# adaLN transformer block with ALiBi attention and a top-4 mixture of experts

A Trainium2 kernel in raw Bass, and a series of changes to it. Each change is traced through the code, then its result is given.

Each engine runs its own program and is ordered against the others only by semaphore counts. PE first forms 23 groups (weight transposes, modulations, projections) in PSUM banks; pe_group counts them, and act_evac or dve_evac say when a bank is empty. The attention loop takes 16 heads as a pipeline: in one step DVE finds row maxima two heads ahead from `ps_max` plus bias_t, ACT turns scores into probabilities, PE sums them with the values, and SP moves q and k rows through DRAM into four slots. Q and k are split into three bf16 parts by ACT, DVE and Pool, and stored by `store_qk` before `load_qk` reads them. After attention, router tables drive up to 47 expert tiles, whose rows are gathered and scattered by Pool and summed by DVE.

## The inputs

The reference program's inputs, by name, type and shape:

~~~text
L0_attn_x: float32 [1, 1024, 256]
L0_attn_Wq: float32 [256, 256]
L0_attn_bq: float32 [256]
L0_attn_Wk: float32 [256, 256]
L0_attn_bk: float32 [256]
L0_attn_Wv: float32 [256, 256]
L0_attn_bv: float32 [256]
L0_attn_Wo: float32 [256, 256]
L0_attn_bo: float32 [256]
L0_attn_slopes: float32 [16]
L0_ffn_router_w: float32 [16, 256]
L0_ffn_expert_bias: float32 [16]
L0_ffn_gate_proj: float32 [16, 256, 224]
L0_ffn_up_proj: float32 [16, 256, 224]
L0_ffn_down_proj: float32 [16, 224, 256]
L0_c: float32 [1, 256]
L0_wmod: float32 [256, 1536]
~~~

## The kernel

This version passes the check below. Parts that the changes do not touch are left out, as marked.

~~~python
from contextlib import ExitStack
import numpy as np
import concourse.bass as bass
from concourse import mybir
F32 = mybir.dt.float32
BF16 = mybir.dt.bfloat16
U32 = mybir.dt.uint32
I32 = mybir.dt.int32
ALU = mybir.AluOpType
ACT = mybir.ActivationFunctionType
AX_X = mybir.AxisListType.X
P = 128
T = 1024
NT = T // P
E = 256
KE = E // P
H = 16
D = E // H
VW = D + 1
CH = 512
NCH = T // CH
TC = CH // P
LN_EPS = 1e-5
GATE_MIN = 0.25
HT = P // D
Q_PARTS = (0, 1, 2, 0, 1, 0)
K_PARTS = (0, 0, 0, 1, 1, 2)
R_QK = 6 * D
R_AL = 6 * TC
R_M = 3
R_ALL = R_QK + R_AL + R_M
W_DIST = T + (NT - 1) * P
DIST0 = (NT - 1) * P
SLOTS = 4
NX = 16
TOPK = 4
INTER = 224
IH = INTER // 2
NTAB = 48
MAX_TILES = (T * TOPK + NX * (P - 1)) // P
def host_constants():
    def bf16_bits(a):
        return (np.ascontiguousarray(a, np.float32).view(np.uint32) >> 16).astype(np.uint16)
# ... lines 44 to 71 left out
def on_partitions(ap, n):
    return bass.AP(ap.tensor, ap.offset, [[0, n]] + [list(a) for a in ap.ap])
def adaln_block(nc, a, out):
    with ExitStack() as ctx:
        def sb(name, shape, dt=F32):
            return ctx.enter_context(nc.sbuf_tensor(name, shape, dt))
        def sem(name):
            return ctx.enter_context(nc.semaphore(name))
        def dram(name, shape, dt):
            return nc.dram_tensor(name, shape, dt, kind="Internal").ap()
# ... lines 82 to 91 left out
        def carver(flat):
            used = [0]
            def carve(shape, dt=F32):
                n = int(np.prod(shape[1:])) * (1 if dt in (F32, U32, I32) else 2) // (1 if dt in (F32, U32, I32) else 4)
                v = flat[0:shape[0], used[0]:used[0] + n]
                used[0] += n
                assert used[0] <= flat.shape[1]
                v = v if dt == F32 else v.bitcast(dt)
                names = "abcdef"[:len(shape) - 1]
                return v.rearrange(f"p ({' '.join(names)}) -> p {' '.join(names)}",
                                   **{c: m for c, m in zip(names[1:], shape[2:])}) if len(shape) > 2 else v
            return carve
# ... lines 104 to 209 left out
        ps = ctx.enter_context(nc.psum_tensor("ps", [P, 8, CH], F32))
# ... lines 211 to 240 left out
        pool_chain = sem("pool_chain")
        raw_mod = sem("raw_mod")
        qk_first = sem("qk_first")
        qk_rest = sem("qk_rest")
        qk_second = sem("qk_second")
        qk_split = sem("qk_split")
        qk_stored = [sem(f"qk_stored{n}") for n in range(3)]
        al_done = sem("al_done")
        al_stored = sem("al_stored")
        v_done = sem("v_done")
        st_in = [sem(f"st_in{s}") for s in range(SLOTS)]
        al_ld = [sem(f"al_ld{s}") for s in range(SLOTS)]
        v_init = sem("v_init")
        slope_cp = sem("slope_cp")
        bias_t_done = sem("bias_t_done")
        bias_d_done = sem("bias_d_done")
        v_staged = sem("v_staged")
        max_ready = sem("max_ready")
        max_used = sem("max_used")
        negm_done = sem("negm_done")
        mT_ready = sem("mT_ready")
        m_chain = sem("m_chain")
# ... lines 263 to 317 left out
        N_GROUPS = 23
        emptied_by = (["dve"] * 3 + ["act", "dve"] * 2 + ["act"] * 16)
        bank_of = [0, 1, 2, 3, 4, 5, 6, 7, 2, 3, 4, 5, 6, 2, 3, 4, 5, 6, 2, 3, 4, 5, 6]
        def count(group, engine):
            return sum(e == engine for e in emptied_by[:group + 1])
        def wait_emptied(eng, group):
            s = dve_evac if emptied_by[group] == "dve" else act_evac
            eng.wait_ge(s, count(group, emptied_by[group]))
        def settle(eng):
            eng.sem_inc(settled, 1)
        def at(i, c, per=SLOTS, k=1):
            return k * (4 * i + c)
        def is0(i):
            return isinstance(i, int) and i == 0
        def steps(eng, step):
            for c in (-2, -1, 0):
                step(0, c)
            with eng.Fori(0, 3) as i:
                for c in range(1, 1 + SLOTS):
                    step(i, c)
            for c in (1, 2, 3):
                step(3, c)
        def tiles(eng, tile, first, last):
            for k in range(first, 8):
                tile(0, k)
            with eng.Fori(2, MAX_TILES // 4) as i:
                for c in range(4):
                    tile(i, c)
            for k in range(MAX_TILES // 4 * 4, last):
                tile(MAX_TILES // 4, k - MAX_TILES // 4 * 4)
        def kind(i, c):
            if isinstance(i, int):
                h = 4 * i + c
                return h + 2 < H, 0 <= h + 1 < H, h >= 0, h >= 1
            return True, True, True, True
        @block.sync
        def _(sp):
# ... lines 355 to 359 left out
            def load_w(n):
                w = a[("Wq", "Wk", "Wv", "Wo")[n]]
                sp.dma_start(w_raw[:, n], w.rearrange("(k p) e -> p k e", p=P)).then_inc(w_in[n], 16)
# ... lines 363 to 365 left out
            sp.dma_start(wmod[:, :, 2 * E:], wm[:, :, 2 * E:]).then_inc(wmod_in[1], 16)
            sp.dma_start(dist[:], a["dist"]).then_inc(dist_in, 16)
            load_w(2)
            load_w(3)
            sp.dma_start(rw_raw, a["router_w"]).then_inc(router_in, 16)
            sp.dma_start(q_st[R_QK:R_QK + R_AL], a["query_rows"].bitcast(BF16).unsqueeze(1).broadcast_to([R_AL, SLOTS, T])).then_inc(rows_in, 16)
            sp.dma_start(k_st[R_QK + R_AL:R_ALL].rearrange("p c s n -> p (c s) n"),
                         a["one_rows"].bitcast(BF16).unsqueeze(1).broadcast_to([R_M, NCH * SLOTS, T])).then_inc(rows_in, 16)
            def store_qk(n):
                f, first, last = ((0, 0, 2), (0, 2, HT), (1, 0, HT))[n]
                p0, p1 = D * first, D * last
                for w, rows in enumerate((q_rows, k_rows)):
                    sp.wait_ge(qk_split, 4 * f + 2 * w + 2)
                    g = 0
                    for k in (3, 2, 1):
                        src = (qk_part[p0:p1, w, f, 0:k, :] if w == 0 else
                               qk_part[p0:p1, w, f, 3 - k:4 - k, :].broadcast_to([p1 - p0, k, T]))
                        sp.dma_start(rows[g:g + k, P * f + p0:P * f + p1, :].rearrange("g r t -> r g t"),
                                     src).then_inc(qk_stored[n], 16)
                        g += k
            def load_qk(i, c):
                s, h = c % SLOTS, at(i, c)
                sp.dma_start(q_st[0:R_QK, s, :], q_rows[:, bass.ds(h * D, D), :]).then_inc(st_in[s], 16)
                for ch in range(NCH):
                    sp.dma_start(k_st[0:R_QK, ch, s, :], k_rows[:, bass.ds(h * D, D), :]).then_inc(st_in[s], 16)
            def load_al(i, c):
                s, h = c % SLOTS, at(i, c)
                for ch in range(NCH):
                    sp.dma_start(k_st[R_QK:R_QK + R_AL, ch, s, :], al_rows[:, bass.ds(h * NT + ch * TC, TC), :]).then_inc(al_ld[s], 16)
            store_qk(0)
            sp.wait_ge(qk_stored[0], 16 * 6)
            load_qk(0, 0)
            load_qk(0, 1)
            store_qk(1)
            sp.wait_ge(al_done, 1)
            sp.wait_ge(sign_done, 1)
            sp.dma_start(al_rows.rearrange("g r n -> r g n"), al_part[:]).then_inc(al_stored, 16)
            sp.wait_ge(al_stored, 16)
            load_al(0, 0)
            load_al(0, 1)
            sp.wait_ge(qk_stored[1], 16 * 6)
            def step(i, c):
                _, rows, _, _ = kind(i, c)
                if not isinstance(i, int) or 2 <= 4 * i + c + 3 < H:
                    if not isinstance(i, int) or 4 * i + c >= 1:
                        sp.wait_ge(st_ready, at(i, c, k=NT))
                    load_qk(i, c + 3)
                    load_al(i, c + 3)
                if rows:
                    g = c + 1
                    sp.wait_ge(m_evac, at(i, g) + 1)
                    sp.dma_start(m_rows[at(i, g)].rearrange("r i x -> (r i) x"), m_row[:]).then_inc(m_stored, 16)
                    sp.wait_ge(m_stored, at(i, g, k=16) + 16)
                    sp.dma_start(q_st[R_QK + R_AL:R_ALL, g % SLOTS, :],
                                 m_rows[at(i, g)].rearrange("r i x -> r (i x)")).then_inc(m_in, 16)
                if is0(i) and c == 0:
                    store_qk(2)
                    sp.wait_ge(qk_stored[2], 16 * 6)
            steps(sp, step)
            for hf in range(NCH):
                sp.wait_ge(xn_done, TC * hf + TC)
                sp.dma_start(xn_rows.rearrange("(t p) e -> p t e", p=P)[:, TC * hf:TC * hf + TC, :],
                             xn[:, TC * hf:TC * hf + TC, :]).then_inc(xn_stored, 16)
            for s in range(4):
# ... lines 430 to 440 left out
        def _(act):
# ... lines 442 to 451 left out
            for ch in range(NCH):
                g = XT + KE * ch
                act.wait_ge(pe_group, g + 1)
                act.activation(hT[:, 0, CH * ch:CH * ch + CH], ps[:, bank_of[g], :], ACT.Identity,
                               bias=modc[:, 0, 0:1], scale=modc[:, 1, 0:1]).then_inc(act_evac, 1)
            def evac_qk(n, g, w, f, ch):
                act.wait_ge(pe_group, g + 1)
                if n >= 2:
                    act.wait_ge(qk_rest, n - 1)
                bias = q_bias_s[:, f:f + 1] if w == 0 else qk_bias[:, 1, f:f + 1]
                act.activation(qk_f[:, n % 2], ps[:, bank_of[g], :], ACT.Identity, bias=bias,
                               scale=D ** -0.5 if w == 0 else 1.0).then_inc(act_evac, 1)
                act.wait_ge(act_evac, count(g, "act"))
                act.copy(qk_part[:, w, f, 0, CH * ch:CH * ch + CH], qk_f[:, n % 2]).then_inc(qk_first, 1)
            def second_part(n, w, f, ch):
                act.wait_ge(qk_rest, n + 1)
                act.copy(qk_part[:, w, f, 1, CH * ch:CH * ch + CH], qk_r[:, n % 2]).then_inc(qk_second, 1)
            def make_bias_t(i, c, third):
                if not (isinstance(i, int) and 4 * i + c < 2):
                    act.wait_ge(max_used, at(i, c - 1, k=16))
                settle(act)
                w = W_DIST // 3
                act.activation(bias_t[:, c % 2, w * third:w * third + w], dist[:, w * third:w * third + w], ACT.Identity,
                               scale=slopes[:, bass.ds(at(i, c), 1)]).then_inc(bias_t_done, 1)
            act.wait_ge(consts_in, 16 * 4)
            act.wait_ge(q_bias_done, 1)
            for n in range(4):
                evac_qk(n, Q0 + n, n // 2, 0, n % 2)
            act.wait_ge(dist_in, 16)
            act.wait_ge(slopes_in, 16)
            for h in range(2):
                for third in range(3):
                    make_bias_t(0, h, third)
            act.activation(table_call[:], table_call[:], ACT.Exp)
            for w in range(2, 4):
                act.wait_ge(pe_group, WV + w - 1)
                act.copy(wT[:, w].rearrange("p k f -> p (k f)"), ps[:, bank_of[WV + w - 2], :]).then_inc(act_evac, 1)
            act.wait_ge(pe_group, MODB + 1)
            act.copy(modc[:, 2:4, :].rearrange("p m k -> p (m k)"), ps[:, bank_of[MODB], 0:2 * KE]).then_inc(raw_mod, 1)
            act.copy(rwT[:].rearrange("p k n -> p (k n)"), ps[:, bank_of[MODB], 32:32 + KE * NX]).then_inc(act_evac, 1)
            act.wait_ge(pe_group, GATE + 1)
            act.copy(gates[:].rearrange("p g e -> p (g e)"), ps[:, bank_of[GATE], :]).then_inc(act_evac, 1)
            for g in range(4):
                act.wait_ge(pe_group, V0 + g + 1)
                act.copy(v_all[:, 2 * g:2 * g + 2, :].rearrange("p t e -> p (t e)"), ps[:, bank_of[V0 + g], :]).then_inc(act_evac, 1)
            for n in range(4, 8):
                evac_qk(n, Q1 + n - 4, (n - 4) // 2, 1, n % 2)
# ... lines 499 to 503 left out
            def step(i, c):
                _, rows, probabilities, output = kind(i, c)
                for j in range(NT):
                    if probabilities:
                        first = is0(i) and c == 0
                        act.wait_ge(st_ready, at(i, c, k=NT) + j + 1)
                        if not first or j >= 4:
                            act.wait_ge(pv_done, at(i, c, k=4) + (j - 4) // 2 + 1)
                        act.activation(probs[:, j % 4, :], ps_st[j % 2].rearrange("p b n -> p (b n)"),
                                       ACT.Exp).then_inc(exp_done, 1)
                    if output and j == 1:
                        evac_o(i, c - 1)
                    if j in (3, 5, 7) and (not isinstance(i, int) or 0 <= 4 * i + c and 4 * i + c + 3 < H):
                        make_bias_t(i, c + 3, (j - 3) // 2)
                    if rows and j == 4:
                        evac_rows(i, c + 1)
            def evac_o(i, c):
                act.wait_ge(pv_done, at(i, c, k=4) + 4)
                if not (is0(i) and c == 0):
                    act.wait_ge(ot_ready, at(i, c) + 1)
                act.copy(o_sb[:], ps_o).then_inc(o_evac, 1)
            def evac_rows(i, g):
                act.wait_ge(mT_ready, at(i, g) + 1)
                if not (is0(i) and g == 0):
                    act.wait_ge(m_stored, at(i, g, k=16))
                act.copy(m_row[:], ps_misc[0:R_M * NT, 256:256 + P]).then_inc(m_evac, 1)
# ... lines 530 to 540 left out
            for g in range(4):
                hf, k = g // KE, g % KE
                act.wait_ge(xnT_ready, g + 1)
                act.activation(hT[:, k, CH * hf:CH * hf + CH], ps[:, 4 + g, :], ACT.Identity,
                               bias=modc[:, 2, k:k + 1], scale=modc[:, 3, k:k + 1]).then_inc(xnT_evac, 1)
            act.wait_ge(top_shift, 1)
            act.activation(top_e, top_w, ACT.Exp).then_inc(top_exp, 1)
            def tile(i, c):
# ... lines 549 to 559 left out
                if k is None or k + 1 < MAX_TILES:
# ... lines 561 to 563 left out
                    act.activation(xT[:, (c + 1) % 2, 0, :], ps[:, 0, 0:P], ACT.Identity,
                                   bias=modc[:, 2, 0:1], scale=modc[:, 3, 0:1]).then_inc(xT_act, 1)
            tiles(act, tile, -1, MAX_TILES + 1)
        @block.gpsimd
        def _(pool):
            pool.dma_start(al_sign[:], a["alibi_sign"]).then_inc(sign_in, 16)
            pool.dma_start(slope_hc[:], bass.AP(a["slopes"].tensor, a["slopes"].offset, [[1, H], [0, NT], [1, 1]])).then_inc(sign_in, 16)
            pool.dma_start(slopes[:], on_partitions(a["slopes"], P)).then_inc(slopes_in, 16)
            for n, b in enumerate(("bq", "bk")):
                pool.dma_start(qk_bias[:, n, :], a[b].rearrange("(k p) -> p k", p=P), allow_slow_non_contiguous=True).then_inc(consts_in, 16)
            pool.dma_start(v_bias[:], on_partitions(a["bv"], P)).then_inc(consts_in, 16)
            pool.dma_start(o_bias[:], on_partitions(a["bo"], P)).then_inc(consts_in, 16)
            pool.dma_start(x_bias[:], on_partitions(a["expert_bias"], P)).then_inc(late_in, 16)
            pool.dma_start(triangle[:].rearrange("p a b -> p (a b)"), a["triangle"].bitcast(BF16)).then_inc(late_in, 16)
            pool.dma_start(route[:], a["route"]).then_inc(late_in, 16)
            pool.memset(v_st[:], 0.0).then_inc(v_init, 1)
            pool.wait_ge(v_init, 1)
            pool.memset(v_st[:, :, :, D:D + 1], 1.0).then_inc(v_init, 1)
            def make_bias_d(i, c):
                s = c % 2
                if not (isinstance(i, int) and 4 * i + c < 2):
                    pool.wait_ge(bias_d_done, at(i, c) - 1)
                pool.tensor_copy(slope_now[:, s, :], slopes[:, bass.ds(at(i, c), 1)]).then_inc(slope_cp, 1)
                pool.wait_ge(slope_cp, at(i, c) + 1)
                if not isinstance(i, int) or 4 * i + c >= SLOTS:
                    pool.wait_ge(st_ready, at(i, c - 3, k=NT))
                settle(pool)
                pool.tensor_scalar(bias_d[:, c % SLOTS, :], dist[:, DIST0:DIST0 + P], slope_now[:, s, :], None,
                                   ALU.mult).then_inc(bias_d_done, 1)
            def stage_v(i, c):
                if not isinstance(i, int) or 4 * i + c >= 2:
                    pool.wait_ge(pv_done, at(i, c - 1, k=4))
                pool.tensor_copy(v_st[:, c % 2, :, 0:D], v_all[:, :, bass.ds(at(i, c, k=D), D)]).then_inc(v_staged, 1)
            chain = [0]
            def link(ins):
                chain[0] += 1
                ins.then_inc(pool_chain, 1)
                pool.wait_ge(pool_chain, chain[0])
            pool.wait_ge(al_in, 16)
# ... lines 603 to 606 left out
            def third_part(n, w, f, ch):
                pool.wait_ge(qk_second, n + 1)
                pool.tensor_tensor(qk_part[:, w, f, 2, CH * ch:CH * ch + CH], qk_r[:, n % 2],
                                   qk_part[:, w, f, 1, CH * ch:CH * ch + CH], ALU.subtract).then_inc(qk_split, 1)
            def rest_of(n, w, f, ch):
                pool.wait_ge(qk_first, n + 1)
                pool.wait_ge(qk_split, n - 1)
                pool.tensor_tensor(qk_r[:, n % 2], qk_f[:, n % 2], qk_part[:, w, f, 0, CH * ch:CH * ch + CH],
                                   ALU.subtract).then_inc(qk_rest, 1)
            for n in range(4):
                third_part(n, n // 2, 0, n % 2)
            link(pool.tensor_copy(al_part[:, 1, :], al_rest[:]))
            pool.tensor_tensor(al_part[:, 2, :], al_rest[:], al_part[:, 1, :], ALU.subtract).then_inc(al_done, 1)
            pool.wait_ge(consts_in, 16 * 4)
            for g in range(4):
                pool.wait_ge(act_evac, count(V0 + g, "act"))
                last = pool.tensor_tensor(v_all[:, 2 * g:2 * g + 2, :], v_all[:, 2 * g:2 * g + 2, :],
                                          v_bias[:].unsqueeze(1).broadcast_to([P, 2, E]), ALU.add)
                last.then_inc(v_done, 1)
            pool.wait_ge(v_init, 2)
            pool.wait_ge(v_done, 4)
            stage_v(0, 0)
            stage_v(0, 1)
            pool.wait_ge(dist_in, 16)
            pool.wait_ge(slopes_in, 16)
            for h in range(3):
                make_bias_d(0, h)
            for n in range(4, 8):
                rest_of(n, (n - 4) // 2, 1, n % 2)
                if n > 4:
                    third_part(n - 1, (n - 5) // 2, 1, (n - 1) % 2)
            third_part(7, 1, 1, 1)
            pool.wait_ge(raw_mod, 1)
# ... lines 640 to 646 left out
            pool.wait_ge(act_evac, count(WO, "act"))
            pool.tensor_tensor(wo_sb[:], wT[:, 3], gates[:, 0:1, :].broadcast_to([P, KE, E]), ALU.mult).then_inc(wo_done, 1)
            link(pool.tensor_tensor(o_bias[:], o_bias[:], gates[:, 0, :], ALU.mult))
            pool.wait_ge(xh_done, NT)
            pool.tensor_tensor(x_sb[:], x_sb[:], o_bias[:].unsqueeze(1).broadcast_to([P, NT, E]), ALU.add).then_inc(xg_done, 1)
            def load_expert(i, c):
                n = at(i, c)
                for half, name in enumerate(("gate_proj", "up_proj")):
                    pool.dma_start(w_gu[:, bass.ds(n, 1), :, INTER * half:INTER * half + INTER],
                                   a[name][bass.ds(n, 1)].rearrange("x (k p) n -> p x k n", p=P)).then_inc(w_done, 16)
                pool.dma_start(w_dn[0:IH, bass.ds(n, 1), :, :],
                               a["down_proj"][bass.ds(n, 1)].rearrange("x (k p) n -> p x k n", p=IH)).then_inc(w_done, 16)
            def step(i, c):
                static = isinstance(i, int)
                h = 4 * i + c if static else None
                if static and h == 0:
                    for n in range(3):
                        pool.wait_ge(qk_stored[n], 16 * 6)
                    pool.wait_ge(al_stored, 16)
                    pool.wait_ge(wo_done, 1)
                    pool.wait_ge(pe_group, N_GROUPS)
                if not static or 1 <= h and h + 1 < H:
                    stage_v(i, c + 1)
                if not static or 0 <= h and h + 3 < H:
                    make_bias_d(i, c + 3)
                if not static or h >= 0:
                    load_expert(i, c)
            steps(pool, step)
            pool.wait_ge(tab_done, 1)
            pool.wait_ge(xn_stored, 32)
            def tile(i, c):
                k = 4 * i + c if isinstance(i, int) else None
                if k is None or 0 <= k + 3 < MAX_TILES:
# ... lines 680 to 683 left out
                    settle(pool)
                    pool.tensor_copy(idx[:, s, :].unsqueeze(1), tab_i[:, bass.ds(at(i, c + 3), 1), :]).then_inc(idx_cp, 1)
                    pool.wait_ge(idx_cp, at(i, c + 3) + 1)
                    settle(pool)
# ... lines 688 to 690 left out
                if k is None or 0 <= k - 3 < MAX_TILES:
                    s = (c - 3) % 4
                    pool.wait_ge(y_evac, at(i, c - 3) + 1)
                    settle(pool)
                    pool.tensor_copy(idx_s[:, s, :].unsqueeze(1), tab_i[:, bass.ds(at(i, c - 3), 1), 1:2]).then_inc(idx_s_cp, 1)
                    pool.wait_ge(idx_s_cp, at(i, c - 3) + 1)
                    settle(pool)
# ... lines 698 to 702 left out
        def _(dve):
            chain = [0]
            dve.sem_inc(ot_used, 1)
            dve.memset(table_call[:], 1.0).then_inc(preload, 1)
            def link(ins):
                chain[0] += 1
                ins.then_inc(dve_chain, 1)
                dve.wait_ge(dve_chain, chain[0])
            for t in range(NT):
# ... lines 712 to 721 left out
            for t in range(NT):
                dve.tensor_scalar(xh[:, t, :], x_sb[:, t, :], mv[:, t, 0:1], rstd[:, t:t + 1],
                                  ALU.subtract, ALU.mult).then_inc(xh_done, 1)
            for w in range(2):
                dve.wait_ge(pe_group, WQ + w + 1)
                dve.tensor_copy(wT[:, w].rearrange("p k f -> p (k f)"), ps[:, bank_of[WQ + w], :]).then_inc(dve_evac, 1)
            dve.wait_ge(sign_in, 32)
            link(dve.tensor_scalar(al_sign[:], al_sign[:], slope_hc[:, 0:1], None, ALU.mult))
# ... lines 730 to 733 left out
            dve.tensor_copy(al_part[:, 3:6, :].rearrange("p g (j n) -> p g j n", n=P),
                            sign_part[:].unsqueeze(3).broadcast_to([P, 3, NT, P])).then_inc(sign_done, 1)
            dve.wait_ge(pe_group, MODA + 1)
            dve.tensor_copy(modc[:, 0:2, :].rearrange("p m k -> p (m k)"), ps[:, bank_of[MODA], 0:2 * KE]).then_inc(dve_evac, 1)
            dve.wait_ge(dve_evac, MODA + 1)
            dve.tensor_scalar(modc[:, 1, :], modc[:, 1, :], 1.0, None, ALU.add).then_inc(mod_done, 1)
            dve.wait_ge(mod_done, 1)
            for ch in range(NCH):
                g = XT + KE * ch + 1
                dve.wait_ge(pe_group, g + 1)
                dve.tensor_scalar(hT[:, 1, CH * ch:CH * ch + CH], ps[:, bank_of[g], :], modc[:, 1, 1:2], modc[:, 0, 1:2],
                                  ALU.mult, ALU.add).then_inc(dve_evac, 1)
            dve.tensor_copy(cond_bc[:], cond_silu[:].unsqueeze(2).broadcast_to([P, KE, P])).then_inc(bc_done, 1)
            dve.tensor_copy(ident_b[:], ident[:])
            dve.wait_ge(consts_in, 16 * 4)
            dve.tensor_scalar(q_bias_s[:], qk_bias[:, 0, :], D ** -0.5, None, ALU.mult).then_inc(q_bias_done, 1)
            for n in range(4):
                w, ch = n // 2, n % 2
# ... lines 752 to 756 left out
                dve.wait_ge(qk_rest, n + 1)
                dve.tensor_copy(qk_part[:, w, 0, 1, CH * ch:CH * ch + CH], qk_r[:, n % 2]).then_inc(qk_second, 1)
            def step(i, c):
                maxima, rows, _, output = kind(i, c)
                g = c + 2
                for q in range(NT):
                    if maxima:
                        if q == 0:
                            dve.wait_ge(bias_t_done, at(i, g, k=3) + 3)
                        for half in range(NCH):
                            n = 2 * q + half
                            dve.wait_ge(max_ready, at(i, g, k=16) + n + 1)
                            settle(dve)
                            off = DIST0 + CH * half - P * q
                            dve.tensor_tensor_reduce(
                                junk[:, half, :], ps_max[half], bias_t[:, g % 2, off:off + CH], 1.0, -3.0e38,
                                ALU.add, ALU.max, mx[:, g % 2, q, half:half + 1]).then_inc(max_used, 1)
                            if rows and n == 0:
                                total_max(i, c + 1)
                            elif rows and n < 5:
                                split_rows(i, c + 1, n - 1)
                    elif rows and q == 0:
                        total_max(i, c + 1)
                        for n in range(4):
                            split_rows(i, c + 1, n)
                    if output and q == 6:
                        normalise(i, c - 1)
            def total_max(i, g):
                dve.wait_ge(max_used, at(i, g, k=16) + 16)
                dve.tensor_reduce(negm[:, g % 2, :], mx[:, g % 2], AX_X, ALU.max, negate=True).then_inc(negm_done, 1)
            def split_rows(i, g, n):
                full, rest, part = negm[:, g % 2, :], m_rest[:], m_part[:, g % 2]
                if n == 0:
                    dve.wait_ge(negm_done, at(i, g) + 1)
                    settle(dve)
                else:
                    dve.wait_ge(m_chain, at(i, g, k=4) + n)
                (dve.tensor_copy(part[:, 0, :], full) if n == 0 else
                 dve.tensor_tensor(rest, full, part[:, 0, :], ALU.subtract) if n == 1 else
                 dve.tensor_copy(part[:, 1, :], rest) if n == 2 else
                 dve.tensor_tensor(part[:, 2, :], rest, part[:, 1, :], ALU.subtract)).then_inc(m_chain, 1)
            def normalise(i, c):
                dve.wait_ge(ot_ready, at(i, c) + 2)
                if not (is0(i) and c == 0):
                    dve.wait_ge(ot_used, at(i, c) + 1)
                dve.reciprocal(rsum[:], ps_ot[:, :, :, D]).then_inc(ot_recip, 1)
                dve.wait_ge(ot_recip, at(i, c) + 1)
                dve.tensor_tensor(attn[:, :, :, bass.ds(at(i, c, k=D), D)].rearrange("p c t d -> p t c d"),
                                  ps_ot[:, :, :, 0:D], rsum[:].unsqueeze(3).broadcast_to([P, TC, NCH, D]),
                                  ALU.mult).then_inc(ot_used, 1)
# ... lines 807 to 840 left out
            def consts(n):
                col[0] += n
                return route[:, col[0] - n:col[0]]
# ... lines 844 to 891 left out
            def tile(i, c):
# ... lines 893 to 899 left out
                if k is None or k + 1 < MAX_TILES:
# ... lines 901 to 903 left out
                    dve.tensor_scalar(xT[:, (c + 1) % 2, 1, :], ps[:, 1, 0:P], modc[:, 3, 1:2], modc[:, 2, 1:2],
                                      ALU.mult, ALU.add).then_inc(xT_dve, 1)
                if k is None or 0 <= k - 2 < MAX_TILES:
                    s = (c - 2) % 4
                    dve.wait_ge(y_ready, at(i, c - 2) + 1)
                    if k is None or k - 2 >= 4:
                        dve.wait_ge(scattered[s], (i + (c - 2) // 4) * 16)
                    dve.tensor_tensor(y_sb[:, s, :], ps[:, 6 + c % 2, 0:E], gates[:, 1, :], ALU.mult).then_inc(y_evac, 1)
            tiles(dve, tile, -1, MAX_TILES + 2)
            for t in range(NT):
                s = t % 6
                dve.wait_ge(z_in[s], 16 * (t // 6 + 1))
                for j in range(TOPK):
                    ins = dve.scalar_tensor_tensor(out=x_sb[:, t, :], in0=z_sb[s][:, j, :], scalar=top_w[:, t, j:j + 1],
                                                   in1=x_sb[:, t, :], op0=ALU.mult, op1=ALU.add)
                    if j < TOPK - 1:
                        link(ins)
                ins.then_inc(acc_done, 1)
        @block.tensor
        def _(pe):
            def group(g):
                b = bank_of[g]
                if b in bank_of[:g]:
                    wait_emptied(pe, max(n for n in range(g) if bank_of[n] == b))
                return ps[:, b, :]
            def transpose_w(w, g):
                pe.wait_ge(w_in[w], 16)
                b = group(g)
                for k in range(KE):
                    for f in range(KE):
                        last = pe.transpose(b[:, k * E + f * P:k * E + f * P + P],
                                            w_raw[:, w, f, k * P:k * P + P], ident[:])
                last.then_inc(pe_group, 1)
            def modulations(b, first, n):
                for m in range(KE * n):
                    for k in range(KE):
                        o = (KE * first + m) * P
                        last = pe.matmul(b[:, m:m + 1], wmod[:, k, o:o + P], cond_silu[:, k:k + 1],
                                         start=(k == 0), stop=(k == KE - 1))
                return last
            def project_t(g, w, f, ch, k):
                b = group(g) if k == 0 else ps[:, bank_of[g], :]
                ins = pe.matmul(b, wT[:, w, k, f * P:f * P + P], hT[:, k, CH * ch:CH * ch + CH],
                                start=(k == 0), stop=(k == KE - 1))
                if k == KE - 1:
                    ins.then_inc(pe_group, 1)
            def later_group(n):
                if n == 0:
                    pe.wait_ge(wmod_in[1], 16)
                    b = group(MODB)
                    modulations(b, 3, 2)
                    pe.wait_ge(router_in, 16)
                    for k in range(KE):
                        last = pe.transpose(b[:, 32 + k * NX:32 + k * NX + NX], rw_raw[:, k * P:k * P + P], ident[0:NX, 0:NX])
                    last.then_inc(pe_group, 1)
                elif n == 1:
                    pe.wait_ge(bc_done, 1)
                    b = group(GATE)
                    for n, m in enumerate((2, 5)):
                        for k in range(KE):
                            last = pe.matmul(b[:, n * E:n * E + E], cond_bc[:, k, :], wmod[:, k, m * E:m * E + E],
                                             start=(k == 0), stop=(k == KE - 1))
                    last.then_inc(pe_group, 1)
                else:
                    pe.wait_ge(act_evac, count(WV, "act"))
                    b = group(V0 + n - 2)
                    for half in range(2):
                        t = 2 * (n - 2) + half
                        for k in range(KE):
                            last = pe.matmul(b[:, half * E:half * E + E], hT[:, k, t * P:t * P + P], wT[:, 2, k, :],
                                             start=(k == 0), stop=(k == KE - 1))
                    last.then_inc(pe_group, 1)
            pe.wait_ge(ident_in, 16)
            for w in range(2):
                transpose_w(w, WQ + w)
            pe.wait_ge(wmod_in[0], 16)
            pe.wait_ge(silu_done, 1)
            modulations(group(MODA), 0, 2).then_inc(pe_group, 1)
            for n in range(4):
                ch, k = n // KE, n % KE
                pe.wait_ge(xh_done, TC * ch + TC)
                b = group(XT + n)
                for t in range(TC):
                    last = pe.transpose(b[:, t * P:t * P + P], xh[:, TC * ch + t, k * P:k * P + P], ident[:])
                last.then_inc(pe_group, 1)
            for g0, w in ((Q0, 0), (K0, 1)):
                for ch in range(NCH):
                    pe.wait_ge(act_evac, count(XT + KE * ch, "act"))
                    pe.wait_ge(dve_evac, count(XT + KE * ch + 1, "dve"))
                    for k in range(KE):
                        project_t(g0 + ch, w, 0, ch, k)
            for w in range(2, 4):
                transpose_w(w, WV - 2 + w)
            for n in range(6):
                later_group(n)
            def step(i, c):
                maxima, rows, probabilities, output = kind(i, c)
                if is0(i) and c == 0:
                    pe.wait_ge(act_evac, count(N_GROUPS - 1, "act"))
                    pe.wait_ge(rows_in, 16 * 2)
                    pe.wait_ge(late_in, 16 * 3)
                for j in range(NT):
                    if maxima:
                        scores(i, c + 2, j, 0)
                    if is0(i) and c == -2:
                        n = j // KE
                        project_t(Q1 + n, n // NCH, 1, n % NCH, j % KE)
                    if probabilities:
                        scores_t(i, c, j)
                    if maxima:
                        scores(i, c + 2, j, 1)
                    if probabilities:
                        own_tile(i, c, j)
                        if j % 2 == 1 and j >= 3:
                            sum_pv(i, c, (j - 3) // 2)
                    if output and j == 1:
                        sum_pv(i, c - 1, 3)
                    if rows and j == 3:
                        rows_t(i, c + 1)
                    if output and j == 5:
                        merge_o(i, c - 1)
            def loaded(i, c):
                pe.wait_ge(st_in[c % SLOTS], 48 * (i + c // SLOTS) + 48)
            def scores(i, c, q, half):
                s = c % SLOTS
                if q == 0 and half == 0:
                    loaded(i, c)
                n = 2 * q + half
                if n >= 2 or not (is0(i) and c == 0):
                    pe.wait_ge(max_used, at(i, c, k=16) + n - 1)
                pe.matmul(ps_max[half], q_st[0:R_QK, s, q * P:q * P + P],
                          k_st[0:R_QK, 0, s, CH * half:CH * half + CH], start=True, stop=True).then_inc(max_ready, 1)
            def scores_t(i, c, j):
                s = c % SLOTS
                if j == 0:
                    pe.wait_ge(m_in, at(i, c, k=16) + 16)
                    pe.wait_ge(al_ld[s], 32 * (i + c // SLOTS) + 32)
                    pe.wait_ge(bias_d_done, at(i, c) + 1)
                if j >= 2 or not (is0(i) and c == 0):
                    pe.wait_ge(exp_done, at(i, c, k=NT) + j - 1)
                for ch in range(NCH):
                    pe.matmul(ps_st[j % 2][:, ch, :], k_st[0:R_ALL, ch, s, j * P:j * P + P],
                              q_st[0:R_ALL, s, CH * ch:CH * ch + CH], start=True, stop=j // TC != ch)
            def own_tile(i, c, j):
                t = j % TC
                pe.matmul(ps_st[j % 2][:, j // TC, t * P:t * P + P], ident[:], bias_d[:, c % SLOTS, :],
                          start=False, stop=True).then_inc(st_ready, 1)
# ... lines 1051 to 1063 left out
            def rows_t(i, g):
                pe.wait_ge(m_chain, at(i, g, k=4) + 4)
                if not (is0(i) and g < 2):
                    pe.wait_ge(ot_used, at(i, g) - 1)
                if is0(i) and g == 0:
                    pe.wait_ge(act_evac, count(Q0, "act"))
                pe.matmul(ps_misc[0:R_M * NT, 256:256 + P], m_part[:, g % 2].rearrange("p r i -> p (r i)"), ident_b[:],
                          start=True, stop=True).then_inc(mT_ready, 1)
            def merge_o(i, c):
                pe.wait_ge(o_evac, at(i, c) + 1)
                if not (is0(i) and c == 0):
                    pe.wait_ge(ot_used, at(i, c) + 1)
                nr = c + 2
                if not (isinstance(i, int) and 4 * i + nr >= H):
                    pe.wait_ge(m_evac, at(i, nr) + 1)
                for t in range(TC):
                    last = pe.matmul(ps_ot[:, t].rearrange("p c d -> p (c d)"), o_sb[:, t * P:t * P + P], merge[:],
                                     start=True, stop=True)
                last.then_inc(ot_ready, 1)
# ... lines 1083 to 1132 left out
            def expert(i, c):
                return pe.value_load(exp_i[0:1, bass.ds(at(i, c), 1)], min_val=0, max_val=NX - 1)
# ... lines 1135 to 1175 left out
_INPUTS = {"x": "L0_attn_x", "Wq": "L0_attn_Wq", "Wk": "L0_attn_Wk", "Wv": "L0_attn_Wv", "Wo": "L0_attn_Wo",
# ... lines 1177 to 1180 left out
def kernel(**inputs):
# ... lines 1182 to 1187 left out
    aps = {n: nc.dram_tensor(f"in_{n}", v.shape, mybir.dt.from_np(v.dtype), kind="ExternalInput").ap()
           for n, v in arrays.items()}
    out = nc.dram_tensor("out_0", (T, E), F32, kind="ExternalOutput").ap()
# ... lines 1191 to 1194 left out
~~~

## The check

Each version is built for the chip and then run in the instruction-level simulator with its race detector on. The run must end, and the outputs must be finite and agree with the reference within bounds. A version can fail by a data race (a PSUM bank conflict among them), a semaphore race, a deadlock, NaN or inf, wrong values, a read of memory that it has not written, or a refusal by the build. The simulator fills memory that was never written with NaN and refuses most reads of bytes that still belong to an earlier tile.

## Change 1, to the kernel above

~~~diff
--- before.py
+++ after.py
@@ -941,13 +941,13 @@
                         last = pe.matmul(b[:, m:m + 1], wmod[:, k, o:o + P], cond_silu[:, k:k + 1],
                                          start=(k == 0), stop=(k == KE - 1))
                 return last
-            def project_t(g, w, f, ch, k):
-                b = group(g) if k == 0 else ps[:, bank_of[g], :]
-                ins = pe.matmul(b, wT[:, w, k, f * P:f * P + P], hT[:, k, CH * ch:CH * ch + CH],
-                                start=(k == 0), stop=(k == KE - 1))
-                if k == KE - 1:
-                    ins.then_inc(pe_group, 1)
-            def later_group(n):
+            def project_t(g0, w, f, ch):
+                b = group(g0 + ch)
+                for k in range(KE):
+                    last = pe.matmul(b, wT[:, w, k, f * P:f * P + P], hT[:, k, CH * ch:CH * ch + CH],
+                                     start=(k == 0), stop=(k == KE - 1))
+                last.then_inc(pe_group, 1)
+            def between(n):
                 if n == 0:
                     pe.wait_ge(wmod_in[1], 16)
                     b = group(MODB)
@@ -964,7 +964,7 @@
                             last = pe.matmul(b[:, n * E:n * E + E], cond_bc[:, k, :], wmod[:, k, m * E:m * E + E],
                                              start=(k == 0), stop=(k == KE - 1))
                     last.then_inc(pe_group, 1)
-                else:
+                elif n < 6:
                     pe.wait_ge(act_evac, count(WV, "act"))
                     b = group(V0 + n - 2)
                     for half in range(2):
@@ -973,6 +973,10 @@
                             last = pe.matmul(b[:, half * E:half * E + E], hT[:, k, t * P:t * P + P], wT[:, 2, k, :],
                                              start=(k == 0), stop=(k == KE - 1))
                     last.then_inc(pe_group, 1)
+                elif n < 8:
+                    project_t(Q1, 0, 1, n - 6)
+                elif n < 10:
+                    project_t(K1, 1, 1, n - 8)
             pe.wait_ge(ident_in, 16)
             for w in range(2):
                 transpose_w(w, WQ + w)
@@ -990,12 +994,11 @@
                 for ch in range(NCH):
                     pe.wait_ge(act_evac, count(XT + KE * ch, "act"))
                     pe.wait_ge(dve_evac, count(XT + KE * ch + 1, "dve"))
-                    for k in range(KE):
-                        project_t(g0 + ch, w, 0, ch, k)
+                    project_t(g0, w, 0, ch)
             for w in range(2, 4):
                 transpose_w(w, WV - 2 + w)
             for n in range(6):
-                later_group(n)
+                between(n)
             def step(i, c):
                 maxima, rows, probabilities, output = kind(i, c)
                 if is0(i) and c == 0:
@@ -1005,9 +1008,8 @@
                 for j in range(NT):
                     if maxima:
                         scores(i, c + 2, j, 0)
-                    if is0(i) and c == -2:
-                        n = j // KE
-                        project_t(Q1 + n, n // NCH, 1, n % NCH, j % KE)
+                    if is0(i) and c == -2 and j % 2 == 0:
+                        between(6 + j // 2)
                     if probabilities:
                         scores_t(i, c, j)
                     if maxima:
~~~

The change makes project_t issue all KE matmuls of a group in one call, and routes the Q1 and K1 projections through between, called at even j of the first step. Two things are to be checked: whether between(6 + j // 2) issues groups Q1 and K1 in the order in which evac_qk counts pe_group, and whether each wait inside group(g0 + ch) is met without later PE work.

`between(6 + j // 2)` runs at j = 0, 2, 4, 6 of the step with c == -2, so n is 6, 7, 8, 9: two halves of Q1, then two of K1. Nineteen groups have raised pe_group before: two transposes, MODA, four XT, four Q0 and K0, two transposes, MODB, GATE, four V0. ACT's `evac_qk(n, Q1 + n - 4, (n - 4) // 2, 1, n % 2)` waits for 20, 21, 22, 23 with the same w and ch. The increment sits on the k = 1 matmul, and the Trainium skill's TensorE page says matmuls complete in program order, so a count covers both terms. The orders agree.

Groups 19 to 22 use banks 3, 4, 5, 6, last held by groups 14 to 17, so `group` waits for act_evac at 10, 11, 12, 13. ACT raises these by copying GATE and three V0 groups, all issued in `for n in range(6)`, and it does so before `evac_qk` with n = 4. The scores in between wait on st_in, which is fed from Q0 and K0, and on max_used for scores already issued. No wait needs later PE work.

Verdict: it passes the check.

Result: the version passed the check.

## Change 2, to the kernel above

~~~diff
--- before.py
+++ after.py
@@ -253,6 +253,7 @@
         v_init = sem("v_init")
         slope_cp = sem("slope_cp")
         bias_t_done = sem("bias_t_done")
+        bias_p_done = sem("bias_p_done")
         bias_d_done = sem("bias_d_done")
         v_staged = sem("v_staged")
         max_ready = sem("max_ready")
@@ -472,7 +473,7 @@
                 settle(act)
                 w = W_DIST // 3
                 act.activation(bias_t[:, c % 2, w * third:w * third + w], dist[:, w * third:w * third + w], ACT.Identity,
-                               scale=slopes[:, bass.ds(at(i, c), 1)]).then_inc(bias_t_done, 1)
+                               scale=slopes[:, bass.ds(at(i, c), 1)]).then_inc(bias_t_done if third < 2 else bias_p_done, 1)
             act.wait_ge(consts_in, 16 * 4)
             act.wait_ge(q_bias_done, 1)
             for n in range(4):
@@ -513,7 +514,7 @@
                                        ACT.Exp).then_inc(exp_done, 1)
                     if output and j == 1:
                         evac_o(i, c - 1)
-                    if j in (3, 5, 7) and (not isinstance(i, int) or 0 <= 4 * i + c and 4 * i + c + 3 < H):
+                    if j in (3, 5) and (not isinstance(i, int) or 0 <= 4 * i + c and 4 * i + c + 3 < H):
                         make_bias_t(i, c + 3, (j - 3) // 2)
                     if rows and j == 4:
                         evac_rows(i, c + 1)
@@ -579,12 +580,19 @@
             pool.memset(v_st[:], 0.0).then_inc(v_init, 1)
             pool.wait_ge(v_init, 1)
             pool.memset(v_st[:, :, :, D:D + 1], 1.0).then_inc(v_init, 1)
+            def take_slope(i, c):
+                if not (isinstance(i, int) and 4 * i + c < 2):
+                    pool.wait_ge(bias_d_done, at(i, c) - 1)
+                pool.tensor_copy(slope_now[:, c % 2, :], slopes[:, bass.ds(at(i, c), 1)]).then_inc(slope_cp, 1)
+                pool.wait_ge(slope_cp, at(i, c) + 1)
+            def make_bias_p(i, c):
+                s = c % 2
+                w = 2 * W_DIST // 3
+                pool.wait_ge(max_used, at(i, c - 1, k=16))
+                settle(pool)
+                pool.tensor_scalar(bias_t[:, s, w:], dist[:, w:], slope_now[:, s, :], None, ALU.mult).then_inc(bias_p_done, 1)
             def make_bias_d(i, c):
                 s = c % 2
-                if not (isinstance(i, int) and 4 * i + c < 2):
-                    pool.wait_ge(bias_d_done, at(i, c) - 1)
-                pool.tensor_copy(slope_now[:, s, :], slopes[:, bass.ds(at(i, c), 1)]).then_inc(slope_cp, 1)
-                pool.wait_ge(slope_cp, at(i, c) + 1)
                 if not isinstance(i, int) or 4 * i + c >= SLOTS:
                     pool.wait_ge(st_ready, at(i, c - 3, k=NT))
                 settle(pool)
@@ -617,6 +625,11 @@
                 third_part(n, n // 2, 0, n % 2)
             link(pool.tensor_copy(al_part[:, 1, :], al_rest[:]))
             pool.tensor_tensor(al_part[:, 2, :], al_rest[:], al_part[:, 1, :], ALU.subtract).then_inc(al_done, 1)
+            pool.wait_ge(dist_in, 16)
+            pool.wait_ge(slopes_in, 16)
+            for h in range(3):
+                take_slope(0, h)
+                make_bias_d(0, h)
             pool.wait_ge(consts_in, 16 * 4)
             for g in range(4):
                 pool.wait_ge(act_evac, count(V0 + g, "act"))
@@ -627,10 +640,6 @@
             pool.wait_ge(v_done, 4)
             stage_v(0, 0)
             stage_v(0, 1)
-            pool.wait_ge(dist_in, 16)
-            pool.wait_ge(slopes_in, 16)
-            for h in range(3):
-                make_bias_d(0, h)
             for n in range(4, 8):
                 rest_of(n, (n - 4) // 2, 1, n % 2)
                 if n > 4:
@@ -668,6 +677,8 @@
                 if not static or 1 <= h and h + 1 < H:
                     stage_v(i, c + 1)
                 if not static or 0 <= h and h + 3 < H:
+                    take_slope(i, c + 3)
+                    make_bias_p(i, c + 3)
                     make_bias_d(i, c + 3)
                 if not static or h >= 0:
                     load_expert(i, c)
@@ -762,7 +773,8 @@
                 for q in range(NT):
                     if maxima:
                         if q == 0:
-                            dve.wait_ge(bias_t_done, at(i, g, k=3) + 3)
+                            dve.wait_ge(bias_t_done, at(i, g, k=2) + 2)
+                            dve.wait_ge(bias_p_done, at(i, g) + 1)
                         for half in range(NCH):
                             n = 2 * q + half
                             dve.wait_ge(max_ready, at(i, g, k=16) + n + 1)
~~~

The change moves the last third of bias_t for later heads from ACT to Pool, signals it on bias_p_done, and builds the first bias_d tiles earlier. Two things are to be checked: whether slope_now keeps a head's slope until make_bias_p and make_bias_d have both read it, and whether bias_p_done, raised by ACT and Pool, reaches at(i, g) + 1 only once head g's third is written.

`take_slope` overwrites slot c % 2 for head h after `pool.wait_ge(bias_d_done, at(i, c) - 1)`, a count of h - 1. bias_d_done rises once per head in order, so `make_bias_d` of head h - 2, the slot's last reader, is finished. `make_bias_p` of that head stands ahead of it, and the Trainium skill's GPSIMD page has each core serve its own 16 partitions, one instruction after another. `pool.wait_ge(slope_cp, at(i, c) + 1)` puts the copy before both reads, so the slope is kept.

In its steps ACT now issues thirds 0 and 1 only, at `j in (3, 5)`. Pool's first increment, head 3, stands behind qk_stored[2]. SP starts `store_qk(2)` after m_evac 2, which needs mT_ready 2, m_chain 8 and so DVE's `split_rows` for head 1, run after DVE has waited for bias_p_done at 3. Counts 1 to 3 are therefore ACT's heads 0 to 2, and 4 to 16 Pool's heads 3 to 15. Both engines' third starts at column 1280, and max_used at 16(h - 1) frees the slot first.

Verdict: it passes the check.

Result: the version passed the check.

## Change 3, on top of change 1

~~~diff
--- before.py
+++ after.py
@@ -244,7 +244,7 @@
         qk_rest = sem("qk_rest")
         qk_second = sem("qk_second")
         qk_split = sem("qk_split")
-        qk_stored = [sem(f"qk_stored{n}") for n in range(3)]
+        qk_stored = [sem("qk_stored0"), sem("qk_stored1")]
         al_done = sem("al_done")
         al_stored = sem("al_stored")
         v_done = sem("v_done")
@@ -371,18 +371,16 @@
             sp.dma_start(q_st[R_QK:R_QK + R_AL], a["query_rows"].bitcast(BF16).unsqueeze(1).broadcast_to([R_AL, SLOTS, T])).then_inc(rows_in, 16)
             sp.dma_start(k_st[R_QK + R_AL:R_ALL].rearrange("p c s n -> p (c s) n"),
                          a["one_rows"].bitcast(BF16).unsqueeze(1).broadcast_to([R_M, NCH * SLOTS, T])).then_inc(rows_in, 16)
-            def store_qk(n):
-                f, first, last = ((0, 0, 2), (0, 2, HT), (1, 0, HT))[n]
-                p0, p1 = D * first, D * last
+            def store_qk(f):
                 for w, rows in enumerate((q_rows, k_rows)):
                     sp.wait_ge(qk_split, 4 * f + 2 * w + 2)
                     g = 0
-                    for k in (3, 2, 1):
-                        src = (qk_part[p0:p1, w, f, 0:k, :] if w == 0 else
-                               qk_part[p0:p1, w, f, 3 - k:4 - k, :].broadcast_to([p1 - p0, k, T]))
-                        sp.dma_start(rows[g:g + k, P * f + p0:P * f + p1, :].rearrange("g r t -> r g t"),
-                                     src).then_inc(qk_stored[n], 16)
-                        g += k
+                    for n in (3, 2, 1):
+                        src = (qk_part[:, w, f, 0:n, :] if w == 0 else
+                               qk_part[:, w, f, 3 - n:4 - n, :].broadcast_to([P, n, T]))
+                        sp.dma_start(rows[g:g + n, P * f:P * f + P, :].rearrange("g r t -> r g t"),
+                                     src).then_inc(qk_stored[f], 16)
+                        g += n
             def load_qk(i, c):
                 s, h = c % SLOTS, at(i, c)
                 sp.dma_start(q_st[0:R_QK, s, :], q_rows[:, bass.ds(h * D, D), :]).then_inc(st_in[s], 16)
@@ -396,14 +394,12 @@
             sp.wait_ge(qk_stored[0], 16 * 6)
             load_qk(0, 0)
             load_qk(0, 1)
-            store_qk(1)
             sp.wait_ge(al_done, 1)
             sp.wait_ge(sign_done, 1)
             sp.dma_start(al_rows.rearrange("g r n -> r g n"), al_part[:]).then_inc(al_stored, 16)
             sp.wait_ge(al_stored, 16)
             load_al(0, 0)
             load_al(0, 1)
-            sp.wait_ge(qk_stored[1], 16 * 6)
             def step(i, c):
                 _, rows, _, _ = kind(i, c)
                 if not isinstance(i, int) or 2 <= 4 * i + c + 3 < H:
@@ -419,8 +415,8 @@
                     sp.dma_start(q_st[R_QK + R_AL:R_ALL, g % SLOTS, :],
                                  m_rows[at(i, g)].rearrange("r i x -> r (i x)")).then_inc(m_in, 16)
                 if is0(i) and c == 0:
-                    store_qk(2)
-                    sp.wait_ge(qk_stored[2], 16 * 6)
+                    store_qk(1)
+                    sp.wait_ge(qk_stored[1], 16 * 6)
             steps(sp, step)
             for hf in range(NCH):
                 sp.wait_ge(xn_done, TC * hf + TC)
@@ -660,8 +656,8 @@
                 static = isinstance(i, int)
                 h = 4 * i + c if static else None
                 if static and h == 0:
-                    for n in range(3):
-                        pool.wait_ge(qk_stored[n], 16 * 6)
+                    for f in range(KE):
+                        pool.wait_ge(qk_stored[f], 16 * 6)
                     pool.wait_ge(al_stored, 16)
                     pool.wait_ge(wo_done, 1)
                     pool.wait_ge(pe_group, N_GROUPS)
@@ -997,8 +993,8 @@
                     project_t(g0, w, 0, ch)
             for w in range(2, 4):
                 transpose_w(w, WV - 2 + w)
-            for n in range(6):
-                between(n)
+            between(0)
+            between(1)
             def step(i, c):
                 maxima, rows, probabilities, output = kind(i, c)
                 if is0(i) and c == 0:
@@ -1008,8 +1004,8 @@
                 for j in range(NT):
                     if maxima:
                         scores(i, c + 2, j, 0)
-                    if is0(i) and c == -2 and j % 2 == 0:
-                        between(6 + j // 2)
+                    if is0(i) and c < 0:
+                        between(NT * (c + 2) + j + 2)
                     if probabilities:
                         scores_t(i, c, j)
                     if maxima:
~~~

The change stores each half of qk_part whole under two qk_stored semaphores, and issues the V0, Q1 and K1 groups one per j in the first step. Two things are to be checked: whether store_qk(0) covers every row that load_qk reads before store_qk(1) completes, and whether the waits of between and scores, now interleaved on PE, can all be met in that order.

`store_qk(0)` sends `qk_part[:, w, f, ...]` on all 128 partitions to rows 0 to 127, which are heads 0 to 7 at D = 16. It waits for qk_split at 2 and 4, and n in (3, 2, 1) fills the six parts, three DMAs for each of q and k. `sp.wait_ge(qk_stored[0], 16 * 6)` precedes the first load, and by the Trainium skill's DMA page the full 16 per transfer means landed data. Steps c = -1 and 0 load heads 2 and 3. `store_qk(1)` and its wait end step c = 0, and head 8, the first above row 127, is loaded in step 5. Every row precedes its load.

At c = -2, `between(NT * (c + 2) + j + 2)` gets n = 2 to 9; at c = -1 it gets 10 to 17, which match no branch. Groups 15 to 22 wait for act_evac at 6 to 13, with 7 asked for each V0: ACT's copies of groups 10 to 17, issued earlier on PE. scores needs st_in, which rests on Q0 and K0 alone, and max_used for scores already issued. No wait looks forward on PE.

Verdict: it passes the check.

Result: the version passed the check.

## Change 4, on top of change 2

~~~diff
--- before.py
+++ after.py
@@ -253,6 +253,7 @@
         v_init = sem("v_init")
         slope_cp = sem("slope_cp")
         bias_t_done = sem("bias_t_done")
+        bias_a_done = sem("bias_a_done")
         bias_p_done = sem("bias_p_done")
         bias_d_done = sem("bias_d_done")
         v_staged = sem("v_staged")
@@ -473,7 +474,7 @@
                 settle(act)
                 w = W_DIST // 3
                 act.activation(bias_t[:, c % 2, w * third:w * third + w], dist[:, w * third:w * third + w], ACT.Identity,
-                               scale=slopes[:, bass.ds(at(i, c), 1)]).then_inc(bias_t_done if third < 2 else bias_p_done, 1)
+                               scale=slopes[:, bass.ds(at(i, c), 1)]).then_inc(bias_t_done if third < 2 else bias_a_done, 1)
             act.wait_ge(consts_in, 16 * 4)
             act.wait_ge(q_bias_done, 1)
             for n in range(4):
@@ -668,18 +669,18 @@
             def step(i, c):
                 static = isinstance(i, int)
                 h = 4 * i + c if static else None
+                if not static or 1 <= h and h + 1 < H:
+                    stage_v(i, c + 1)
+                if not static or 0 <= h and h + 3 < H:
+                    take_slope(i, c + 3)
+                    make_bias_p(i, c + 3)
+                    make_bias_d(i, c + 3)
                 if static and h == 0:
                     for n in range(3):
                         pool.wait_ge(qk_stored[n], 16 * 6)
                     pool.wait_ge(al_stored, 16)
                     pool.wait_ge(wo_done, 1)
                     pool.wait_ge(pe_group, N_GROUPS)
-                if not static or 1 <= h and h + 1 < H:
-                    stage_v(i, c + 1)
-                if not static or 0 <= h and h + 3 < H:
-                    take_slope(i, c + 3)
-                    make_bias_p(i, c + 3)
-                    make_bias_d(i, c + 3)
                 if not static or h >= 0:
                     load_expert(i, c)
             steps(pool, step)
@@ -774,7 +775,10 @@
                     if maxima:
                         if q == 0:
                             dve.wait_ge(bias_t_done, at(i, g, k=2) + 2)
-                            dve.wait_ge(bias_p_done, at(i, g) + 1)
+                            if is0(i):
+                                dve.wait_ge(bias_a_done, g + 1)
+                            else:
+                                dve.wait_ge(bias_p_done, at(i, g) - 2)
                         for half in range(NCH):
                             n = 2 * q + half
                             dve.wait_ge(max_ready, at(i, g, k=16) + n + 1)
~~~

The change gives ACT's last third its own semaphore, bias_a_done, has DVE choose between it and bias_p_done, and moves Pool's waits at h == 0 below the bias work. Two things are to be checked: whether bias_a_done at g + 1 and bias_p_done at at(i, g) - 2 each match head g, and whether the moved waits still precede every Pool write they guard.

`is0(i)` holds only for the Python integer 0, so DVE's first branch runs at c = -2, -1, 0 with g = 0, 1, 2 and waits for bias_a_done at 1, 2, 3. Those are ACT's third 2 of heads 0 to 2, which the version it starts from counted first on bias_p_done; in its steps ACT issues thirds 0 and 1 only. From head 3 on, DVE waits for bias_p_done at h - 2. Only Pool raises it, once for each of heads 3 to 15, so head 3 is 1 and head 15 is 13. Each count names its head.

At h == 0 `stage_v` is skipped, and the work now ahead of the moved waits writes slope_now, bias_t slot 1 and bias_d slot 3. `take_slope` waits for bias_d_done at 2. `make_bias_p` waits for max_used at 32, after DVE has read head 1 and so passed ACT's bias_a_done at 2. Slot 3 of bias_d is a first use. The moved waits still stand before `load_expert(i, c)` of head 0, the writer of w_gu and w_dn.

Verdict: it passes the check.

Result: the version passed the check.
